# A change to a kernel

A Trainium2 kernel in Tile for eight cores. Each change is traced through the code before it is run; then its result is given, and at the end why.

## The reference

~~~python
import numpy as np
import jax
import jax.numpy as jnp
def _softmax(x, axis=-1):
    return jax.nn.softmax(x, axis=axis)
def _gelu(x):
    return jax.nn.gelu(x, approximate=True)
def _silu(x):
    return jax.nn.silu(x)
def _sigmoid(x):
    return jax.nn.sigmoid(x)
def _layernorm(x, axis=-1, eps=1e-05):
    m = jnp.mean(x, axis=axis, keepdims=True)
    v = jnp.var(x, axis=axis, keepdims=True)
    return (x - m) / jnp.sqrt(v + eps)
def _scatter_add(tgt, idx, src, axis=0):
    return tgt.at[idx].add(src)
def _segment_sum(src, seg, n):
    return jax.ops.segment_sum(src, seg, n)
kernel_name = 'mk_seq_postln_d1_jaxref_r8_bfee4a'
def setup_float32(seed: int=0):
    np.random.seed(seed)
    _w = jnp.asarray
    def _L0_attn_setup():
        import jax, jax.numpy as jnp
        import numpy as np
        B, L, D, H = (2, 256, 128, 16)
        C = D // H
        SCALE = 1.0 / np.sqrt(D).astype(np.float32)
        key = jax.random.key(0)
        ks = jax.random.split(key, 5)
        return {'x': jax.random.normal(ks[0], (B, L, D), dtype=jnp.float32), 'w_qkv': jax.random.normal(ks[1], (3 * D, D), dtype=jnp.float32) * (1.0 / np.sqrt(D)), 'b_qkv': jax.random.normal(ks[2], (3 * D,), dtype=jnp.float32) * 0.02, 'w_o': jax.random.normal(ks[3], (D, D), dtype=jnp.float32) * (1.0 / np.sqrt(D)), 'b_o': jax.random.normal(ks[4], (D,), dtype=jnp.float32) * 0.02}
    _L0_attn_in = _L0_attn_setup()
    def _L0_ffn_setup():
        import jax, jax.numpy as jnp
        import numpy as np
        NUM_EXPERTS = 8
        N_EMBD = 128
        D_FF = 4 * N_EMBD
        B, S = (4, 256)
        key = jax.random.key(0)
        ks = jax.random.split(key, 6)
        x = jax.random.normal(ks[0], (B, S, N_EMBD), dtype=jnp.float32)
        gate_w = jax.random.normal(ks[1], (N_EMBD, NUM_EXPERTS), dtype=jnp.float32) * 0.02
        w1 = jax.random.normal(ks[2], (NUM_EXPERTS, N_EMBD, D_FF), dtype=jnp.float32) * 0.02
        b1 = jnp.zeros((NUM_EXPERTS, D_FF), dtype=jnp.float32)
        w2 = jax.random.normal(ks[3], (NUM_EXPERTS, D_FF, N_EMBD), dtype=jnp.float32) * 0.02
        b2 = jnp.zeros((NUM_EXPERTS, N_EMBD), dtype=jnp.float32)
        return {'x': x, 'gate_w': gate_w, 'w1': w1, 'b1': b1, 'w2': w2, 'b2': b2}
    _L0_ffn_in = _L0_ffn_setup()
    _d = {'L0_attn_x': _L0_attn_in['x'], 'L0_attn_w_qkv': _L0_attn_in['w_qkv'], 'L0_attn_b_qkv': _L0_attn_in['b_qkv'], 'L0_attn_w_o': _L0_attn_in['w_o'], 'L0_attn_b_o': _L0_attn_in['b_o'], 'L0_ffn_gate_w': _L0_ffn_in['gate_w'], 'L0_ffn_w1': _L0_ffn_in['w1'], 'L0_ffn_b1': _L0_ffn_in['b1'], 'L0_ffn_w2': _L0_ffn_in['w2'], 'L0_ffn_b2': _L0_ffn_in['b2']}
    _x0 = _d['L0_attn_x']
    _d['L0_attn_x'] = jax.random.normal(jax.random.fold_in(jax.random.key(0), 1), (8, 512, 128), dtype=_x0.dtype)
    del _x0
    return _d
def reference_float32(L0_attn_x, L0_attn_w_qkv, L0_attn_b_qkv, L0_attn_w_o, L0_attn_b_o, L0_ffn_gate_w, L0_ffn_w1, L0_ffn_b1, L0_ffn_w2, L0_ffn_b2):
    def _L0_attn_ref(x, w_qkv, b_qkv, w_o, b_o):
        import jax, jax.numpy as jnp
        import numpy as np
        B, L, D, H = (2, 256, 128, 16)
        C = D // H
        SCALE = 1.0 / np.sqrt(D).astype(np.float32)
        b, l, d = x.shape
        h, c = (H, d // H)
        qkv = jnp.einsum('bld,ed->ble', x, w_qkv) + b_qkv
        q, k, v = jnp.split(qkv, 3, axis=-1)
        q = q.reshape(b, l, h, c)
        k = k.reshape(b, l, h, c)
        v = v.reshape(b, l, h, c)
        attn = jax.nn.softmax(jnp.einsum('blhc,bmhc->bhlm', q, k) * SCALE, axis=-1)
        heads = jnp.einsum('bhlm,bmhc->blhc', attn, v).reshape(b, l, d)
        return jnp.einsum('bld,ed->ble', heads, w_o) + b_o + x
    def _L0_ffn_ref(x, gate_w, w1, b1, w2, b2):
        import jax, jax.numpy as jnp
        import numpy as np
        NUM_EXPERTS = 8
        N_EMBD = 128
        D_FF = 4 * N_EMBD
        B, S = (4, 256)
        Bb, Ss, D = x.shape
        x_flat = x.reshape(-1, D)
        router_logits = x_flat @ gate_w
        router_probs = jax.nn.softmax(router_logits, axis=-1)
        expert_idx = jnp.argmax(router_probs, axis=-1)
        expert_w = jnp.take_along_axis(router_probs, expert_idx[:, None], axis=1)[:, 0]
        out = jnp.zeros_like(x_flat)
        for e in range(NUM_EXPERTS):
            h = jax.nn.gelu(x_flat @ w1[e] + b1[e], approximate=False)
            y = h @ w2[e] + b2[e]
            sel = expert_idx == e
            out = out + jnp.where(sel, expert_w, 0.0)[:, None] * y
        return out.reshape(Bb, Ss, D)
    x = L0_attn_x
    x = _layernorm(x + _L0_attn_ref(x, L0_attn_w_qkv, L0_attn_b_qkv, L0_attn_w_o, L0_attn_b_o), axis=-1)
    x = _layernorm(x + _L0_ffn_ref(x, L0_ffn_gate_w, L0_ffn_w1, L0_ffn_b1, L0_ffn_w2, L0_ffn_b2), axis=-1)
    return x
_drawn_inputs = setup_float32
def setup_float32(seed=0):
    import zlib
    import numpy as np
    out = dict(_drawn_inputs(seed))
    spreads = {'L0_ffn_b1': (0.0, 0.8), 'L0_ffn_b2': (0.0, 0.477)}
    factors = {'L0_attn_b_qkv': 4.89,
     'L0_attn_b_o': 5.421,
     'L0_ffn_gate_w': 3.068,
     'L0_ffn_w1': 6.179,
     'L0_ffn_w2': 5.617}
    for name, (base, spread) in spreads.items():
        noise = np.random.default_rng([zlib.crc32(name.encode()), seed]).standard_normal(out[name].shape)
        drawn = base * np.exp(spread * noise) if base else spread * noise
        out[name] = jnp.asarray(drawn.astype(out[name].dtype))
    for name, factor in factors.items():
        out[name] = (out[name] * factor).astype(out[name].dtype)
    return out
def setup_inputs():
    return {k: jnp.asarray(v).astype(jnp.bfloat16) for k, v in setup_float32(0).items()}
def reference(**inputs):
    out = reference_float32(**{k: v.astype(jnp.float32) for k, v in inputs.items()})
    return jax.tree.map(lambda v: v.astype(jnp.bfloat16), out)
~~~

## The kernel

This version passes the check below.

~~~python
import numpy as np
import concourse.bass as bass
import concourse.tile as tile
from concourse import mybir
from concourse.libnrt import get_dma_mask_from_physical, PhysicalAddress, ArmIdentity
BF = mybir.dt.bfloat16
F16 = mybir.dt.float16
F32 = mybir.dt.float32
I32 = mybir.dt.int32
U32 = mybir.dt.uint32
AF = mybir.ActivationFunctionType
OP = mybir.AluOpType
AX = mybir.AxisListType
ET = mybir.EngineType
SCALE = float(1.0 / np.sqrt(128.0))
EPS = 1e-5
CAP = 96
NS = 3
CAPB = 64
SAFE = 36.0
def input_shard_spec():
    return {"L0_attn_x": (("core_a", "core_b", "hbm"), None, None)}
def phys_of(arm, logical):
    for k in range(128):
        a = ArmIdentity(arm.node_id_4 * 128 + k, n=512 if arm.node_id_4 else 128)
        if a.logical == logical:
            return k
    raise AssertionError
def kernel(tc, ins, outs):
    nc = tc.nc
    out = outs[0]
    x = ins["L0_attn_x"]
    wqkv, bqkv = ins["L0_attn_w_qkv"], ins["L0_attn_b_qkv"]
    wo, bo = ins["L0_attn_w_o"], ins["L0_attn_b_o"]
    gw, w1, b1, w2, b2 = (ins["L0_ffn_" + k] for k in ("gate_w", "w1", "b1", "w2", "b2"))
    ar = np.arange(128)
    cf = np.zeros((128, 3 * 128 + 4 + 8 + 8 + 8 + 4), np.float32)
    cf[:, 0:128] = np.eye(128)
    cf[:, 128:256] = ar[:, None] < ar[None, :]
    cf[:, 256:384] = (ar[:, None] // 8) == (ar[None, :] // 8)
    for i in range(4):
        cf[:, 384 + i] = ((ar // 8) % 4 == i)
    for e in range(8):
        cf[:, 388 + e] = ar + CAP * e
        cf[0, 396 + e] = CAP * e
        cf[0, 404 + e] = CAPB * e
    for b in range(4):
        cf[:, 412 + b] = ar + 128 * b
    cf_d = nc.inline_tensor(cf, name="constf")
    from contextlib import ExitStack
    with ExitStack() as st:
        P1 = st.enter_context(tc.tile_pool(name="p1", bufs=1))
        PW = st.enter_context(tc.tile_pool(name="pw", bufs=3))
        PP = st.enter_context(tc.tile_pool(name="pp", bufs=8))
        psS = st.enter_context(tc.tile_pool(name="psS", bufs=2, space=bass.MemoryType.PSUM))
        psN = st.enter_context(tc.tile_pool(name="psN", bufs=2, space=bass.MemoryType.PSUM))
        psM = st.enter_context(tc.tile_pool(name="psM", bufs=2, space=bass.MemoryType.PSUM))
        nc.scalar.preload_act_table_set("natural_log_exp_and_others")
        def T(shape, dt, name):
            return P1.tile(shape, dt, name=name)
        x_sb = T([128, 4, 128], BF, "x_sb")
        nc.sync.dma_start(out=x_sb[:], in_=x[0].rearrange("(p t) d -> p t d", p=128))
        wq_sb = T([128, 3, 128], BF, "wq_sb")
        nc.scalar.dma_start(out=wq_sb[:], in_=wqkv[:, :].rearrange("(t p) d -> p t d", p=128))
        bq_sb = T([128, 3], BF, "bq_sb")
        nc.sync.dma_start(out=bq_sb[:], in_=bqkv[:].rearrange("(t p) -> p t", p=128))
        cst = T([128, 416], F32, "cst")
        nc.sync.dma_start(out=cst[:], in_=cf_d[:, :])
        wo_sb = T([128, 128], BF, "wo_sb")
        nc.sync.dma_start(out=wo_sb[:], in_=wo[:, :])
        gw_sb = T([128, 8], BF, "gw_sb")
        nc.sync.dma_start(out=gw_sb[:], in_=gw[:, :])
        bo_sb = T([128, 1], BF, "bo_sb")
        nc.sync.dma_start(out=bo_sb[:], in_=bo[:].rearrange("(e o) -> e o", o=1))
        w1_sb = T([128, 8, 512], BF, "w1_sb")
        w10 = T([128, 8, 512], BF, "w10")
        nc.sync.dma_start(out=w1_sb[:], in_=w1[:, :, :].rearrange("e p f -> p e f"))
        nc.sync.dma_start(out=w10[:], in_=w1[:, 0:1, :].rearrange("e o f -> o e f").broadcast_to([128, 8, 512]))
        w1p = T([128, 8, 512], BF, "w1p")
        w2_sb = T([128, 8, 4, 128], BF, "w2_sb")
        b2_sb = T([8, 128], BF, "b2_sb")
        b2B = T([128, 4, 128], BF, "b2B")
        ysb = T([128, 8, 128], BF, "ysb")
        iof = T([128, 128], F32, "iof")
        idb = T([128, 128], BF, "idb")
        z32 = T([128, 512], BF, "z32")
        onz = T([128, 4, 32], BF, "onz")
        vz = T([128, 4, 4, 128], BF, "vz")
        mhalf = T([128, 3], F32, "mhalf")
        ebase = T([128, 8], F32, "ebase")
        onesb = T([128, 128], BF, "onesb")
        ones16 = T([128, 128], F16, "ones16")
        onesA = T([128, 128], F16, "onesA")
        eid = T([128, NS, 128], F16, "eid")
        onr = T([128, 128], BF, "onr")
        iota8 = T([128, 8], U32, "iota8")
        iosl = T([128, 8 * CAP], F16, "iosl")
        sid = T([128, 8, 128], F16, "sid")
        sidB = T([128, 4, 128], F16, "sidB")
        posB = T([128, 128], F16, "posB")
        lands = [T([128, 8, 2, 128], BF, f"land{k}") for k in range(2)]
        bqf = T([128, 3], F32, "bqf")
        bm0 = T([128, 1], F32, "bm0")
        def transp(dst, srcs, copy, pool=None, tag="m"):
            ps = (pool or psM).tile([128, 512], BF, name="ps_t", tag=tag)
            for n, s in enumerate(srcs):
                nc.tensor.transpose(ps[:, n * 128:(n + 1) * 128], s, idb[:])
            copy(dst, ps[:, 0:128 * len(srcs)])
        x1b = T([128, 5, 128], BF, "x1b")
        xT = T([128, 512], BF, "xT")
        wT = T([128, 384], BF, "wT")
        qT = T([128, 512], BF, "qT")
        kT = T([128, 512], BF, "kT")
        kTm = T([128, 4, 512], BF, "kTm")
        with tc.manual_schedule(engines={ET.Activation, ET.PE, ET.DVE, ET.Pool}):
            nc.gpsimd.iota(iof[:], pattern=[[1, 128]], base=0, channel_multiplier=-1, allow_small_or_imprecise_dtypes=True)
            nc.vector.memset(z32[:], 0.0)
            nc.vector.tensor_scalar(idb[:], iof[:], 0.0, None, op0=OP.is_equal)
            warm = psS.tile([128, 2, 512], F32, name="S")
            def warm_up(n, w):
                for _ in range(n):
                    nc.tensor.matmul(warm[:, 0, 0:w], lhsT=z32[:, 0:128], rhs=z32[:, 0:w], start=True, stop=True)
            warm_up(4, 512)
            nc.gpsimd.memset(vz[:].rearrange("p a b c -> p (a b c)").bitcast(U32), 0)
            nc.gpsimd.tensor_copy(bqf[:], bq_sb[:])
            nc.vector.memset(onz[:], 0.0)
            for i in range(4):
                nc.vector.memset(onz[:, i, 8 * i:8 * i + 8], 1.0)
            nc.vector.memset(mhalf[:], -0.5)
            nc.vector.memset(ebase[:], float(np.e))
            nc.vector.memset(onesb[:], 1.0)
            nc.vector.memset(ones16[:], 1.0)
            nc.vector.memset(x1b[:, :, 0:1], 1.0)
            nc.vector.memset(onr[:], 0.0)
            nc.vector.memset(onesA[:], 1.0)
            nc.vector.memset(onesA[:, CAP:CAP + 1], 0.0)
            nc.vector.memset(eid[:], 0.0)
            nc.vector.memset(onr[0:1, :], 1.0)
            nc.vector.memset(onr[32:33, :], 1.0)
            nc.gpsimd.tensor_tensor(bm0[:], bqf[:, 1:2], cst[:, 384:385], op=OP.mult)
            transp(xT[:], [x_sb[:, t, :] for t in range(4)], nc.vector.tensor_copy, psN, "nd")
            warm_up(1, 256)
            transp(wT[:, 128:256], [wq_sb[:, 1, :]], nc.scalar.copy)
            transp(wT[:, 0:128], [wq_sb[:, 0, :]], nc.scalar.copy, psN, "nd")
            warm_up(2, 256)
            psk = [psM.tile([128, 256], F32, name="ps_k0", tag="m") for _ in range(2)]
            for h in range(2):
                nc.tensor.matmul(psk[h][:], lhsT=wT[:, 128:256], rhs=xT[:, 256 * h:256 * h + 256], start=True, stop=True)
            psq = psN.tile([128, 512], F32, name="ps_q", tag="nd")
            nc.tensor.matmul(psq[:], lhsT=wT[:, 0:128], rhs=xT[:], start=True, stop=True)
            warm_up(4, 256)
            nc.vector.tensor_scalar(kTm[:, 0, 0:256], psk[0][:], bqf[:, 1:2], cst[:, 384:385], op0=OP.add, op1=OP.mult)
            nc.scalar.activation(kTm[:, 0, 256:512], psk[1][:], AF.Identity, bias=bm0[:], scale=cst[:, 384:385])
            nc.scalar.activation(qT[:, 0:128], psq[:, 0:128], AF.Identity, bias=bqf[:, 0:1])
            for h in range(2):
                nc.vector.tensor_scalar(kT[:, 256 * h:256 * h + 256], psk[h][:], bqf[:, 1:2], None, op0=OP.add)
            transp(wT[:, 256:384], [wq_sb[:, 2, :]], nc.vector.tensor_copy, psN, "nd")
        nc.sync.dma_start(out=w2_sb[:], in_=w2[:, :, :].rearrange("e (c p) d -> p e c d", p=128))
        nc.sync.dma_start(out=b2_sb[:], in_=b2[:, :])
        nc.sync.dma_start(out=ysb[CAP:CAP + 1], in_=b2[:, :].rearrange("(o e) d -> o e d", o=1))
        for k in range(2):
            nc.sync.dma_start(out=b2B[64 * k:64 * k + 64],
                              in_=b2[:, :].rearrange("(o e k) d -> o e k d", o=1, k=2)[:, :, k].broadcast_to([64, 4, 128]))
        def keep_warm(nd, n, first=False):
            for k in range(n):
                nc.tensor.matmul(nd[:, 256:512], lhsT=z32[:, 0:128], rhs=z32[:, 0:256], start=first, stop=first,
                                 skip_group_check=True)
        def v_proj():
            psv = psM.tile([128, 512], F32, name="ps_v", tag="m")
            for mc in range(4):
                sl = slice(mc * 128, (mc + 1) * 128)
                nc.tensor.matmul(psv[:, sl], lhsT=xT[:, sl], rhs=wT[:, 256:384], start=True, stop=True)
            nc.vector.tensor_scalar(kTm[:, 1, :], kT[:], cst[:, 385:386], None, op0=OP.mult)
            for i in range(4):
                src = psv[:].rearrange("p (m j c) -> p m j c", m=4, j=4)[:, :, :, 8 * i:8 * i + 8]
                dst = vz[:, i].rearrange("p m (j c) -> p m j c", j=4)[:, :, :, 8 * i:8 * i + 8]
                nc.vector.tensor_copy(dst, src)
                if i < 2:
                    nc.vector.tensor_scalar(kTm[:, i + 2, :], kT[:], cst[:, 386 + i:387 + i], None, op0=OP.mult)
            nc.vector.tensor_scalar(qT[:, 128:512], psq[:, 128:512], bqf[:, 0:1], None, op0=OP.add)
        WG = T([128, 136], BF, "WG")
        WGl = T([128, 8], BF, "WGl")
        XG = T([128, 136], BF, "XG")
        brow = T([128, 136], BF, "brow")
        gwf = T([128, 8], F32, "gwf")
        gwh = T([128, 8], BF, "gwh")
        gwl = T([128, 8], BF, "gwl")
        XGl = T([128, 8], BF, "XGl")
        trib = T([128, 128], BF, "trib")
        blkb = T([128, 128], BF, "blkb")
        id16 = T([128, 128], F16, "id16")
        baser = T([128, 2, 8], BF, "baser")
        flag = T([128, 1], I32, "flag")
        fb = T([128, 1], F32, "fb")
        sq = T([128, 2, 512], BF, "sq")
        mm = T([128, 2], F32, "mm")
        bd = T([128, 1], F32, "bd")
        def pool_w1(es):
            for e in es:
                nc.gpsimd.tensor_tensor(w1p[:, e, :], w1_sb[:, e, :], w10[:, e, :], op=OP.subtract)
        def pool_a():
            nc.gpsimd.memset(brow[:], 0.0)
            nc.gpsimd.tensor_scalar(XG[:, 0:128], cst[:, 0:128], 2.0, None, op0=OP.mult)
            nc.gpsimd.iota(iota8[:], pattern=[[1, 8]], base=0, channel_multiplier=0, allow_small_or_imprecise_dtypes=True)
            nc.gpsimd.iota(iosl[:], pattern=[[1, 8 * CAP]], base=0, channel_multiplier=0, allow_small_or_imprecise_dtypes=True)
            nc.gpsimd.iota(sid[:], pattern=[[CAP, 8], [0, 128]], base=0, channel_multiplier=1, allow_small_or_imprecise_dtypes=True)
            nc.gpsimd.iota(sid[CAP:CAP + 1], pattern=[[1, 8], [0, 128]], base=0, channel_multiplier=0, allow_small_or_imprecise_dtypes=True)
            nc.gpsimd.iota(sidB[:], pattern=[[128, 4], [0, 128]], base=0, channel_multiplier=1, allow_small_or_imprecise_dtypes=True)
            nc.gpsimd.tensor_copy(trib[:], cst[:, 128:256])
            nc.gpsimd.tensor_copy(baser[:].rearrange("p a b -> p (a b)"), cst[:, 396:412])
            nc.gpsimd.tensor_copy(id16[:], cst[:, 0:128])
            nc.gpsimd.tensor_copy(blkb[:], cst[:, 256:384])
            nc.gpsimd.tensor_tensor(sq[:, 0, :], qT[:], qT[:], op=OP.mult)
            nc.gpsimd.tensor_tensor(sq[:, 1, :], kT[:], kT[:], op=OP.mult)
            pool_w1(range(5))
        def pool_b():
            pool_w1(range(5, 8))
            nc.sync.dma_start(out=w1p[0:1], in_=b1[:, :].rearrange("(o e) f -> o e f", o=1))
        def pool_c():
            for ld in lands:
                nc.gpsimd.memset(ld[:].rearrange("p a b c -> p (a b c)").bitcast(U32), 0)
        def derived_a():
            transp(WG[:, 0:128], [wo_sb[:]], nc.vector.tensor_copy)
            psg = psM.tile([128, 8], F32, name="ps_gm", tag="m")
            nc.tensor.matmul(psg[:], lhsT=onesb[:], rhs=gw_sb[:], start=True, stop=True)
            nc.vector.scalar_tensor_tensor(gwf[:], psg[:], -1.0 / 128, gw_sb[:], op0=OP.mult, op1=OP.add)
            nc.vector.tensor_copy(gwh[:], gwf[:])
            nc.vector.tensor_tensor(gwl[:], gwf[:], gwh[:], op=OP.subtract)
            nc.vector.tensor_scalar(XG[:, 128:136], gwh[:], 2.0, None, op0=OP.mult)
            nc.vector.tensor_scalar(XGl[:], gwl[:], 2.0, None, op0=OP.mult)
        def derived_b():
            psg = psM.tile([128, 8], F32, name="ps_wg", tag="m")
            nc.tensor.matmul(psg[:], lhsT=wo_sb[:], rhs=gwh[:], start=True, stop=False)
            nc.tensor.matmul(psg[:], lhsT=wo_sb[:], rhs=gwl[:], start=False, stop=True)
            nc.vector.tensor_copy(WG[:, 128:136], psg[:])
            nc.vector.tensor_tensor(WGl[:], psg[:], WG[:, 128:136], op=OP.subtract)
        def derived_c():
            psb = psM.tile([1, 136], F32, name="ps_br", tag="m")
            kw = dict(skip_group_check=True)
            nc.tensor.matmul(psb[:, 0:128], lhsT=bo_sb[:], rhs=idb[:], start=True, stop=False, **kw)
            nc.tensor.matmul(psb[:, 128:136], lhsT=bo_sb[:], rhs=gwh[:], start=False, stop=False, **kw)
            nc.tensor.matmul(psb[:, 128:136], lhsT=bo_sb[:], rhs=gwl[:], start=False, stop=False, **kw)
            nc.tensor.matmul(psb[:, 128:136], lhsT=bq_sb[:, 2:3], rhs=WGl[:], start=False, stop=False, **kw)
            nc.tensor.matmul(psb[:], lhsT=bq_sb[:, 2:3], rhs=WG[:], start=False, stop=True, **kw)
            nc.vector.tensor_copy(brow[0:1, :], psb[:])
            nc.vector.tensor_tensor(brow[32:33, :], psb[:], brow[0:1, :], op=OP.subtract)
        def guard(n):
            ps = psM.tile([128, 512], F32, name="ps_bd", tag="m")
            nc.tensor.matmul(ps[:], lhsT=blkb[:], rhs=sq[:, n, :], start=True, stop=True)
            nc.vector.tensor_reduce(mm[:, n:n + 1], ps[:], axis=AX.X, op=OP.max)
            if n == 1:
                nc.vector.tensor_tensor(bd[:], mm[:, 0:1], mm[:, 1:2], op=OP.mult)
        def guard_diag():
            db = T([128, 128], BF, "db")
            nc.vector.tensor_scalar(db[:], idb[:], bd[:], None, op0=OP.mult)
            return db
        def guard_flag(db):
            ps2 = psM.tile([128, 128], F32, name="ps_bd2", tag="m")
            nc.tensor.matmul(ps2[:], lhsT=onesb[:], rhs=db[:], start=True, stop=True)
            bm = T([128, 1], F32, "bm")
            nc.vector.tensor_reduce(bm[:], ps2[:], axis=AX.X, op=OP.max)
            nc.vector.tensor_scalar(fb[:], bm[:], (SAFE / SCALE) ** 2, None, op0=OP.is_gt)
        headsT = T([128, 512], BF, "headsT")
        x1 = T([128, 5, 128], F32, "x1")
        pw_ = T([128, 5], F32, "pw_")
        oh = T([128, 5, 8], BF, "oh")
        yos = [T([128, 2, 128], BF, f"yo{k}") for k in range(2)]
        yf = T([128, 4, 128], BF, "yf")
        perm = T([128, NS, 8 * CAP], BF, "perm")
        posT = T([128, NS * 128], F16, "posT")
        permB = T([128, 512], BF, "permB")
        permTB = T([128, 4, 128], BF, "permTB")
        xsB = T([128, 512], BF, "xsB")
        ysB = T([128, 4, 128], BF, "ysB")
        def qk(u):
            c, i, jp = u // 8, (u // 2) % 4, u % 2
            S = psS.tile([128, 2, 512], F32, name="S")
            for mc in range(4):
                for hh in range(2):
                    r = slice(32 * (2 * jp + hh), 32 * (2 * jp + hh) + 32)
                    nc.tensor.matmul(S[:, hh, mc * 128:(mc + 1) * 128], lhsT=kTm[r, i, mc * 128:(mc + 1) * 128],
                                     rhs=qT[r, c * 128:(c + 1) * 128], start=True, stop=True,
                                     tile_position=(32 * (2 * jp + hh), 0))
            pt = PP.tile([128, 2, 512], BF, name="pt")
            nc.scalar.activation(pt[:], S[:], AF.Exp, scale=SCALE)
            return pt
        def av(nd, i, pts):
            kw = dict(skip_group_check=True)
            for mc in range(4):
                for dn in range(2):
                    for j in range(4):
                        r = slice(32 * j, 32 * j + 32)
                        nc.tensor.matmul(nd[r, dn * 128:(dn + 1) * 128],
                                         lhsT=onz[:, i, :] if dn else vz[:, i, mc, r],
                                         rhs=pts[j // 2][:, j % 2, mc * 128:(mc + 1) * 128],
                                         start=(i == 0 and mc == 0 and dn == 0), stop=(i == 3 and mc == 3),
                                         tile_position=(0, 32 * j), **kw)
        def norm_rc(nd):
            rc = PW.tile([128, 128], F32, name="rc")
            nc.vector.reciprocal(rc[:], nd[:, 128:256])
            return rc
        def norm_mul(t, nd, rc):
            nc.vector.tensor_tensor(headsT[:, t * 128:(t + 1) * 128], nd[:, 0:128], rc[:], op=OP.mult)
        def z_x(t, pz, xt=None):
            xt = xT[:, t * 128:(t + 1) * 128] if xt is None else xt
            kw = dict(skip_group_check=True)
            nc.tensor.matmul(pz[:], lhsT=xt, rhs=XG[:], start=True, stop=False, **kw)
            nc.tensor.matmul(pz[:, 128:136], lhsT=xt, rhs=XGl[:], start=False, stop=False, **kw)
            nc.tensor.matmul(pz[:], lhsT=onr[:], rhs=brow[:], start=False, stop=False, **kw)
        def z_h(t, pz, ht=None):
            ht = headsT[:, t * 128:(t + 1) * 128] if ht is None else ht
            kw = dict(skip_group_check=True)
            nc.tensor.matmul(pz[:, 128:136], lhsT=ht, rhs=WGl[:], start=False, stop=False, **kw)
            nc.tensor.matmul(pz[:], lhsT=ht, rhs=WG[:], start=False, stop=True, **kw)
        def z_mm(t, xt=None, ht=None):
            pz = psM.tile([128, 136], F32, name="ps_z", tag="m")
            z_x(t, pz, xt)
            z_h(t, pz, ht)
            return pz
        def ln_stats(src, mv=None, rs=None):
            bs = PW.tile([128, 6], F32, name="bs")
            nc.vector.bn_stats(bs[:], src)
            mv = PW.tile([128, 2], F32, name="mv") if mv is None else mv
            nc.vector.bn_aggr(mv[:], bs[:])
            ve = PW.tile([128, 1], F32, name="ve")
            nc.vector.tensor_scalar(ve[:], mv[:, 1:2], EPS, None, op0=OP.add)
            rs = PW.tile([128, 1], F32, name="rs") if rs is None else rs
            nc.gpsimd.tensor_tensor(rs[:], ve[:], mhalf[:, 0:1], op=OP.pow)
            return mv, rs
        def onehot(t, pz):
            L = pz[:, 128:136]
            mx = PW.tile([128, 8], F32, name="mx")
            nc.vector.max(mx[:], L)
            yield
            ix = PW.tile([128, 8], U32, name="ix")
            nc.vector.max_index(ix[:], mx[:], L)
            yield
            nc.vector.tensor_tensor(oh[:, t, :], iota8[:], ix[:, 0:1].broadcast_to([128, 8]), op=OP.is_equal)
            if t < NS:
                nc.vector.tensor_copy(eid[:, t, CAP:CAP + 1], ix[:, 0:1])
            yield L, mx
        def x1_out(t, pz, mv, rs, which):
            dst, lo = (x1b, 1) if which == 0 else (x1, 0)
            nc.vector.tensor_scalar(dst[:, t, lo:128], pz[:, lo:128], mv[:, 0:1], rs[:], op0=OP.subtract, op1=OP.mult)
        def prob_pow(L, mx, rs):
            Ls = PW.tile([128, 8], F32, name="Ls")
            nc.vector.tensor_scalar(Ls[:], L, mx[:, 0:1], rs[:], op0=OP.subtract, op1=OP.mult)
            ex = PW.tile([128, 8], F32, name="ex")
            nc.gpsimd.tensor_tensor(ex[:], ebase[:], Ls[:], op=OP.pow)
            return ex
        def prob_red(ex):
            sm = PW.tile([128, 1], F32, name="sm")
            nc.vector.reduce_sum(sm[:], ex[:], axis=AX.X)
            return sm
        def prob_rcp(t, sm):
            nc.vector.reciprocal(pw_[:, t:t + 1], sm[:])
        def prob_sum(t, ex):
            prob_rcp(t, prob_red(ex))
        def stats_onehot(t, pz):
            o = onehot(t, pz)
            next(o)
            bs = PW.tile([128, 6], F32, name="bs")
            nc.vector.bn_stats(bs[:], pz[:, 0:128])
            next(o)
            mv = PW.tile([128, 2], F32, name="mv")
            nc.vector.bn_aggr(mv[:], bs[:])
            L, mx = next(o)
            ve = PW.tile([128, 1], F32, name="ve")
            nc.vector.tensor_scalar(ve[:], mv[:, 1:2], EPS, None, op0=OP.add)
            rs = PW.tile([128, 1], F32, name="rs")
            nc.gpsimd.tensor_tensor(rs[:], ve[:], mhalf[:, 0:1], op=OP.pow)
            return mv, rs, L, mx
        def post_dve(t, pz):
            mv, rs, L, mx = stats_onehot(t, pz)
            x1_out(t, pz, mv, rs, 0)
            x1_out(t, pz, mv, rs, 1)
            return prob_pow(L, mx, rs)
        def rank_mm(t):
            pk = psM.tile([128, 8], F32, name="ps_k", tag="m")
            nc.tensor.matmul(pk[:], lhsT=onr[:], rhs=baser[:, t // NS, :], start=True, stop=False)
            for tt in range(t % NS):
                nc.tensor.matmul(pk[:], lhsT=onesb[:], rhs=oh[:, tt, :], start=False, stop=False)
            nc.tensor.matmul(pk[:], lhsT=trib[:], rhs=oh[:, t, :], start=False, stop=True)
            return pk
        def rank_dve(t, pk, mid=None):
            jk = PW.tile([128, 8], F32, name="jk")
            pos = PW.tile([128, 1], F32, name="pos")
            nc.vector.scalar_tensor_tensor(jk[:], pk[:], 1.0, oh[:, t, :], op0=OP.mult, op1=OP.mult, accum_out=pos[:])
            if t < NS:
                nc.vector.tensor_scalar(perm[:, t, :], iosl[:], pos[:], None, op0=OP.is_equal)
            else:
                nc.vector.tensor_scalar(permB[:], iosl[:, 0:512], pos[:], None, op0=OP.is_equal)
                mid()
            dp = PW.tile([128, 128], F16, name="dp")
            nc.vector.tensor_scalar(dp[:], id16[:], pos[:], None, op0=OP.mult)
            return dp
        def pos_mm(t, dp, pp=None):
            if pp is None:
                pp = psM.tile([128, 144], F32, name="ps_p", tag="m")[:]
            nc.tensor.matmul(pp[:, 0:128], lhsT=(onesA if t < NS else ones16)[:], rhs=dp[:], start=True, stop=t >= NS)
            if t < NS:
                nc.tensor.matmul(pp[:, 0:128], lhsT=eid[:, t, :], rhs=id16[:], start=False, stop=True)
            return pp
        def pos_bc(t, pp):
            sl = slice(t * 128, (t + 1) * 128)
            nc.vector.tensor_copy(posT[:, sl], pp[:, 0:128])
        def build_permT(t, e0=0, e1=8):
            sl = slice(128 * t, 128 * t + 128)
            pb = posT[0:CAP + 1, sl].rearrange("p (o n) -> p o n", o=1).broadcast_to([CAP + 1, e1 - e0, 128])
            nc.vector.tensor_tensor(permT[0:CAP + 1, e0:e1, sl], pb, sid[0:CAP + 1, e0:e1], op=OP.is_equal)
        xs = T([128, 8 * CAP], BF, "xs")
        permT = T([128, 8, NS * 128], BF, "permT")
        H = 4 * CAP
        def gather_mm(h, ps, ts):
            for t in ts:
                nc.tensor.matmul(ps[:], lhsT=x1b[:, t, :], rhs=perm[:, t, h * H:(h + 1) * H],
                                 start=(t == 0), stop=(t == NS - 1))
        def gather_ev(h, ps, copy):
            copy(xs[:, h * H:(h + 1) * H], ps[:])
        def count_mm(ps):
            for t in range(4):
                o = 128 + 8 * (t // NS)
                nc.tensor.matmul(ps[:, o:o + 8], lhsT=onesb[:], rhs=oh[:, t, :], start=(t in (0, NS)), stop=(t in (NS - 1, 3)),
                                 skip_group_check=True)
        def overflow_dve(ps):
            cm = PW.tile([128, 2], F32, name="cm")
            nc.vector.tensor_reduce(cm[:], ps[:, 128:144].rearrange("p (a b) -> p a b", a=2), axis=AX.X, op=OP.max)
            fb2 = PW.tile([128, 1], F32, name="fb2")
            def over_a():
                nc.vector.tensor_scalar(fb2[:], cm[:, 0:1], float(CAP), fb[:], op0=OP.is_gt, op1=OP.max)
            def over_b():
                nc.vector.tensor_scalar(flag[:], cm[:, 1:2], float(CAPB), fb2[:], op0=OP.is_gt, op1=OP.max)
            return over_a, over_b
        def gather_b():
            ps = psM.tile([128, 512], F32, name="ps_g", tag="m")
            nc.tensor.matmul(ps[:], lhsT=x1b[:, 3, :], rhs=permB[:], start=True, stop=True)
            for k in range(2):
                sl = slice(256 * k, 256 * k + 256)
                nc.vector.tensor_copy(xsB[:, sl], ps[:, sl])
        def permT_b(pp, over):
            nc.vector.tensor_copy(posB[:], pp[:, 0:128])
            over[0]()
            pb = posB[:].rearrange("p (o n) -> p o n", o=1).broadcast_to([128, 4, 128])
            nc.vector.tensor_tensor(permTB[:], pb, sidB[:], op=OP.is_equal)
            over[1]()
        def ffn1_b(k):
            S = psS.tile([128, 2, 512], F32, name="S")
            for e in range(4):
                for c in range(4):
                    o = (e % 2) * 256 + c * 64
                    nc.tensor.matmul(S[:, e // 2, o:o + 64], lhsT=w1p[:, 4 * k + e, c * 128:(c + 1) * 128],
                                     rhs=xsB[:, (4 * k + e) * 64:(4 * k + e) * 64 + 64], start=True, stop=True)
            h = PP.tile([128, 2, 512], BF, name="pt")
            nc.scalar.activation(h[:], S[:], AF.Gelu)
            return h
        def ffn2_b_mm(ps, k, h):
            for e in range(4):
                q = 64 * (e % 2)
                for c in range(4):
                    o = (e % 2) * 256 + c * 64
                    nc.tensor.matmul(ps[q:q + 64, e // 2, :], lhsT=h[:, e // 2, o:o + 64],
                                     rhs=w2_sb[:, 4 * k + e, c, :], start=(c == 0), stop=(c == 3),
                                     tile_position=(0, q), skip_group_check=True)
        def ffn2_b_ev(ps, k):
            nc.scalar.copy(ysB[:, 2 * k:2 * k + 2, :], ps[:])
        def combine_b_mm(ps, rhs, first):
            for b in range(4):
                nc.tensor.matmul(ps, lhsT=permTB[:, b, :], rhs=rhs[:, b, :], start=(first and b == 0),
                                 stop=(not first and b == 3))
        hs = T([128, 8, 4, CAP], BF, "hs")
        def ffn1_sparse(e2):
            S = psS.tile([128, 2, 512], F32, name="S")
            for k in range(2):
                e = 2 * e2 + k
                for c in range(4):
                    nc.tensor.matmul(S[:, k, c * CAP:(c + 1) * CAP], lhsT=w1p[:, e, c * 128:(c + 1) * 128],
                                     rhs=xs[:, e * CAP:(e + 1) * CAP], start=True, stop=True)
            nc.scalar.activation(hs[:, 2 * e2:2 * e2 + 2].rearrange("p a b c -> p a (b c)"), S[:, :, 0:4 * CAP], AF.Gelu)
        def ffn2_sparse_mm(ps, e0, es):
            for e in es:
                for c in range(4):
                    nc.tensor.matmul(ps[0:CAP, e - e0, :], lhsT=hs[:, e, c, :], rhs=w2_sb[:, e, c, :],
                                     start=(c == 0), stop=(c == 3), skip_group_check=True)
        def ffn2_sparse_ev(ps, e0, n, copy):
            copy(ysb[0:CAP, e0:e0 + n, :], ps[0:CAP])
        def combine_mm(t, ps):
            for e in range(8):
                nc.tensor.matmul(ps, lhsT=permT[0:CAP + 1, e, t * 128:(t + 1) * 128], rhs=ysb[0:CAP + 1, e, :],
                                 start=(e == 0), stop=(e == 7))
            return ps
        accs = T([128, 4, 128], F32, "accs")
        mvs = T([128, 4, 2], F32, "mvs")
        rss = T([128, 4], F32, "rss")
        ves = T([128, 4], F32, "ves")
        def combine_acc(t, ps):
            nc.vector.scalar_tensor_tensor(accs[:, t, :], ps, pw_[:, t:t + 1], x1[:, t, :], op0=OP.mult, op1=OP.add)
        bss = [T([128, 6], F32, f"bs{t}") for t in range(4)]
        def ln_bn(t):
            nc.vector.bn_stats(bss[t][:], accs[:, t, :])
        def ln_ve(t0):
            for t in (t0, t0 + 1):
                nc.vector.bn_aggr(mvs[:, t, :], bss[t][:])
            nc.vector.tensor_scalar(ves[:, t0:t0 + 2], mvs[:, t0:t0 + 2, 1], EPS, None, op0=OP.add)
        def ln_pow(t0):
            nc.gpsimd.tensor_tensor(rss[:, t0:t0 + 2], ves[:, t0:t0 + 2], mhalf[:, 0:2], op=OP.pow)
        def final_out(t):
            nc.vector.tensor_scalar(yos[t // 2][:, t % 2, :], accs[:, t, :], mvs[:, t, 0:1], rss[:, t:t + 1],
                                    op0=OP.subtract, op1=OP.mult)
        nms = T([128, 4], F32, "nms")
        def final_nm(t):
            nc.vector.scalar_tensor_tensor(nms[:, t:t + 1], mvs[:, t, 0:1], -1.0, rss[:, t:t + 1], op0=OP.mult, op1=OP.mult)
        def final_act(t):
            nc.scalar.activation(yos[t // 2][:, t % 2, :], accs[:, t, :], AF.Identity, bias=nms[:, t:t + 1], scale=rss[:, t:t + 1])
        x1T = T([128, 128], BF, "x1T")
        def x1_transpose(t):
            ps = psM.tile([128, 128], BF, name="ps_xt", tag="m")
            nc.tensor.transpose(ps[:], x1b[:, t, :], idb[:])
            nc.vector.tensor_copy(x1T[:], ps[:])
        def ffn1_dense(e2):
            S = psS.tile([128, 2, 512], F32, name="S")
            for k in range(2):
                e = e2 * 2 + k
                for c in range(4):
                    nc.tensor.matmul(S[:, k, c * 128:(c + 1) * 128], lhsT=w1p[:, e, c * 128:(c + 1) * 128],
                                     rhs=x1T[:], start=True, stop=True)
            h = PP.tile([128, 2, 512], BF, name="pt")
            nc.scalar.activation(h[:], S[:], AF.Gelu)
            return h
        def dense_init(t):
            G = PW.tile([128, 8], F32, name="G")
            nc.vector.tensor_scalar(G[:], oh[:, t, :], pw_[:, t:t + 1], None, op0=OP.mult)
            psg = psM.tile([8, 128], F32, name="ps_gt", tag="m")
            nc.tensor.transpose(psg[:], G[:], cst[:, 0:128])
            GT = PW.tile([8, 128], BF, name="GT")
            nc.vector.tensor_copy(GT[:], psg[:])
            psb = psM.tile([128, 128], F32, name="ps_b", tag="m")
            nc.tensor.matmul(psb[:], lhsT=GT[:], rhs=b2_sb[:], start=True, stop=True)
            acc = PW.tile([128, 128], F32, name="acc_d")
            nc.vector.tensor_tensor(acc[:], psb[:], x1[:, t, :], op=OP.add)
            return G, acc
        def ffn2_dense_mm(e2, h):
            psy = psM.tile([128, 2, 128], F32, name="ps_y", tag="m")
            for k in range(2):
                for c in range(4):
                    nc.tensor.matmul(psy[:, k, :], lhsT=h[:, k, c * 128:(c + 1) * 128], rhs=w2_sb[:, 2 * e2 + k, c, :],
                                     start=(c == 0), stop=(c == 3))
            return psy
        def ffn2_dense_acc(e2, psy, G, acc):
            for k in range(2):
                e = 2 * e2 + k
                nc.vector.scalar_tensor_tensor(acc[:], psy[:, k, :], G[:, e:e + 1], acc[:], op0=OP.mult, op1=OP.add)
        def ffn2_dense(e2, h, G, acc):
            ffn2_dense_acc(e2, ffn2_dense_mm(e2, h), G, acc)
        def exact_tile(t):
            qf = T([128, 128], BF, "qf")
            nc.vector.tensor_copy(qf[:], qT[:, bass.ds(t * 128, 128)])
            xf = T([128, 128], BF, "xf")
            nc.vector.tensor_copy(xf[:], xT[:, bass.ds(t * 128, 128)])
            ph = psM.tile([128, 128], F32, name="ps_h", tag="m")
            for j in range(4):
                for i in range(4):
                    r = slice(32 * j, 32 * j + 32)
                    d0 = 32 * j + 8 * i
                    S = psS.tile([128, 2, 512], F32, name="S")
                    nc.tensor.matmul(S[:, 0, :], lhsT=qf[r, :], rhs=kTm[r, i, :], start=True, stop=True,
                                     tile_position=(32 * j, 0))
                    m = PW.tile([128, 1], F32, name="em")
                    nc.vector.reduce_max(m[:], S[:, 0, :], axis=AX.X)
                    nm = PW.tile([128, 1], F32, name="enm")
                    nc.vector.tensor_scalar(nm[:], m[:], -SCALE, None, op0=OP.mult)
                    pe = PP.tile([128, 2, 512], BF, name="pt")
                    dn = PW.tile([128, 1], F32, name="edn")
                    nc.scalar.activation(pe[:, 0, :], S[:, 0, :], AF.Exp, bias=nm[:], scale=SCALE, accum_out=dn[:])
                    rd = PW.tile([128, 1], F32, name="erd")
                    nc.vector.reciprocal(rd[:], dn[:])
                    nc.vector.tensor_scalar(pe[:, 0, :], pe[:, 0, :], rd[:], None, op0=OP.mult)
                    pst = psM.tile([128, 512], BF, name="ps_et", tag="m")
                    for mc in range(4):
                        nc.tensor.transpose(pst[:, mc * 128:(mc + 1) * 128], pe[:, 0, mc * 128:(mc + 1) * 128], idb[:])
                    nc.vector.tensor_copy(pe[:, 1, :], pst[:])
                    for mc in range(4):
                        nc.tensor.matmul(ph[:, d0:d0 + 8], lhsT=pe[:, 1, mc * 128:(mc + 1) * 128],
                                         rhs=vz[:, i, mc, d0:d0 + 8], start=(mc == 0), stop=(mc == 3))
            hb = PW.tile([128, 128], BF, name="hb")
            nc.vector.tensor_copy(hb[:], ph[:])
            hf = T([128, 128], BF, "hf")
            transp(hf[:], [hb[:]], nc.vector.tensor_copy)
            prob_sum(4, post_dve(4, z_mm(4, xf[:], hf[:])))
            x1_transpose(4)
            G, acc = dense_init(4)
            for e2 in range(4):
                ffn2_dense(e2, ffn1_dense(e2), G, acc)
            mv, rs = ln_stats(acc[:])
            yt = T([128, 128], BF, "yt")
            nc.vector.tensor_scalar(yt[:], acc[:], mv[:, 0:1], rs[:], op0=OP.subtract, op1=OP.mult)
            nc.vector.tensor_copy(yf[:, bass.ds(t, 1), :].rearrange("p o d -> p (o d)"), yt[:])
            nc.vector.tensor_copy(accs[:, bass.ds(t, 1), :].rearrange("p o d -> p (o d)"), acc[:])
            nc.vector.tensor_copy(mvs[:, bass.ds(t, 1), :].rearrange("p o d -> p (o d)"), mv[:])
            vt = PW.tile([128, 1], F32, name="vt")
            nc.vector.tensor_scalar(vt[:], mv[:, 1:2], EPS, None, op0=OP.add)
            nc.gpsimd.tensor_copy(ves[:, bass.ds(t, 1)], vt[:])
        def exact_all():
            with tc.For_i(0, 4, 1) as t:
                exact_tile(t)
            nc.gpsimd.tensor_copy(yos[0][:], yf[:, 0:2, :])
        with tc.manual_schedule(engines={ET.Activation, ET.PE, ET.DVE, ET.Pool}):
            nds, ex, dp = {}, {}, {}
            def new_nd(c):
                nds[c] = psN.tile([128, 512], F32, name="nd", tag="nd")
                return nds[c]
            pts = {0: qk(0), 1: qk(1)}
            v_proj()
            pool_a()
            keep_warm(new_nd(0), 6, True)
            def attn_qk(u):
                if u < 32:
                    pts[u] = qk(u)
            def attn_av(P):
                c, i = P // 4, P % 4
                av(nds[c], i, (pts.pop(2 * P), pts.pop(2 * P + 1)))
            warm_n = {0: 4, 3: 1, 4: 1, 5: 0, 7: 0, 8: 1, 12: 1, 13: 0, 14: 0}
            for P in range(15):
                c, i = P // 4 - 1, P % 4
                attn_qk(2 * P + 2)
                if i == 0 and P > 0:
                    new_nd(P // 4)
                if P == 2:
                    derived_b()
                if P == 3:
                    derived_c()
                if P in (5, 7):
                    guard((P - 5) // 2)
                if P == 9:
                    guard_flag(db)
                if c >= 0 and i == 2:
                    dp[c] = rank_dve(c, rank_mm(c))
                    if c < 2:
                        prob_sum(c, ex[c])
                if c >= 0 and i == 3:
                    pos_bc(c, pos_mm(c, dp[c]))
                if P == 13:
                    g0 = psN.tile([128, H], F32, name="ps_g0", tag="nd")
                    gather_mm(0, g0, (0, 1))
                keep_warm(nds[P // 4], warm_n.get(P, 2), i == 0)
                attn_qk(2 * P + 3)
                if P == 14:
                    build_permT(1)
                    g1 = psM.tile([128, H], F32, name="ps_g", tag="m")
                    gather_mm(1, g1, (0, 1))
                attn_av(P)
                if P == 0:
                    derived_a()
                if i == 3:
                    norm_mul(P // 4, nds[P // 4], norm_rc(nds[P // 4]))
                if c >= 0 and i == 0:
                    ex[c] = post_dve(c, z_mm(c))
                    if c == 0:
                        pool_b()
                    if c == 1:
                        pool_c()
                if P == 9:
                    build_permT(0)
                if P == 7:
                    db = guard_diag()
            nc.scalar.preload_act_table_set("gelu_and_others")
            gather_mm(0, g0, (2,))
            attn_av(15)
            gather_ev(0, g0, nc.vector.tensor_copy)
            prob_sum(2, ex[2])
            rc3 = norm_rc(nds[3])
            gather_mm(1, g1, (2,))
            gather_ev(1, g1, nc.scalar.copy)
            ffn1_sparse(0)
            pp2 = pos_mm(2, dp[2])
            norm_mul(3, nds[3], rc3)
            pos_bc(2, pp2)
            build_permT(2, 0, 4)
            pz = psN.tile([128, 136], F32, name="ps_z3", tag="nd")
            z_x(3, pz)
            ffn1_sparse(1)
            z_h(3, pz)
            mv, rs, L, mx = stats_onehot(3, pz)
            ys0 = psN.tile([128, 4, 128], F32, name="ps_ys", tag="nd")
            ffn1_sparse(2)
            ffn2_sparse_mm(ys0, 0, (0,))
            ffn1_sparse(3)
            dpB = rank_dve(3, rank_mm(3), lambda: x1_out(3, pz, mv, rs, 0))
            ffn2_sparse_mm(ys0, 0, (1, 2, 3))
            ffn2_sparse_ev(ys0, 0, 4, nc.scalar.copy)
            sy = psS.tile([128, 2, 512], F32, name="S")
            ys1 = sy[:, 0, 0:256].rearrange("p (a b) -> p a b", a=2)
            ffn2_sparse_mm(ys1, 4, (4,))
            ex3 = prob_pow(L, mx, rs)
            gather_b()
            ffn2_sparse_mm(ys1, 4, (5,))
            ffn2_sparse_ev(ys1, 4, 2, nc.scalar.copy)
            ys2 = psM.tile([128, 2, 128], F32, name="ps_ys", tag="m")
            ffn2_sparse_mm(ys2, 6, (6, 7))
            ffn2_sparse_ev(ys2, 6, 2, nc.scalar.copy)
            build_permT(2, 4, 8)
            pp = pos_mm(3, dpB, sy[:, 1, 0:144])
            count_mm(pp)
            permT_b(pp, overflow_dve(pp))
            hB = [ffn1_b(0)]
            x1_out(3, pz, mv, rs, 1)
            hB.append(ffn1_b(1))
            c0 = combine_mm(0, psM.tile([128, 128], F32, name="ps_c0", tag="m")[:])
            combine_acc(0, c0)
            sm = prob_red(ex3)
            c3 = psS.tile([128, 2, 512], F32, name="S")[:, 0, 0:128]
            y3a = psN.tile([128, 2, 128], F32, name="ps_y3a", tag="nd")
            c1 = combine_mm(1, psN.tile([128, 128], F32, name="ps_cb", tag="nd")[:])
            ln_bn(0)
            combine_acc(1, c1)
            prob_rcp(3, sm)
            combine_b_mm(c3, b2B, True)
            ffn2_b_mm(y3a, 0, hB[0])
            ffn2_b_ev(y3a, 0)
            y3b = psM.tile([128, 2, 128], F32, name="ps_y3", tag="m")
            ffn2_b_mm(y3b, 1, hB[1])
            ffn2_b_ev(y3b, 1)
            ln_bn(1)
            ln_ve(0)
            ln_pow(0)
            c2 = combine_mm(2, psN.tile([128, 128], F32, name="ps_cb", tag="nd")[:])
            combine_b_mm(c3, ysB, False)
            for t in (1, 0):
                final_nm(t)
                final_act(t)
            combine_acc(2, c2)
            combine_acc(3, c3)
            ln_bn(2)
            ln_bn(3)
            ln_ve(2)
            rv = nc.values_load(flag[0:1, 0:1], min_val=0, max_val=1, skip_runtime_bounds_check_because="0 or 1 by is_gt")
            with tc.If(rv > 0, preferred_fallthrough_block=False):
                exact_all()
        with tc.collective(replica_groups=[list(range(8))], shared_outs=[ld[:] for ld in lands], sems=2) as cc:
            def send(k):
                for arm in tc.SwitchCoreId([ET.Pool], n=128):
                    rank = arm.logical % 8
                    base = arm.logical - rank
                    root = phys_of(arm, base)
                    if rank != 0:
                        pa = PhysicalAddress.from_phys(root)
                        cc.remote_dma(lands[k][:, rank], yos[k][:], remote_sem=cc.sems[k], pid=pa.pnc, routing_id=pa.rid,
                                      dma_engine_mask=get_dma_mask_from_physical(int(arm) % 128, root))
                    elif k == 0:
                        cc.wait_entry_barrier(synchronizes=[ld[:] for ld in lands])
                    else:
                        inc = 0
                        for r in range(1, 8):
                            inc += bin(get_dma_mask_from_physical(phys_of(arm, base + r), int(arm) % 128)).count("1")
                        for j in range(2):
                            cc.wait_inc(cc.sems[j], inc, acquire=[lands[j][:]])
            send(0)
            with tc.manual_schedule(engines={ET.DVE, ET.Pool}):
                ln_pow(2)
                final_out(3)
                final_out(2)
            send(1)
        ov = out[:, :, :].rearrange("r (p t) d -> p r t d", p=128)
        nc.sync.dma_start(out=ov[:, 0, 0:2], in_=yos[0][:])
        nc.sync.dma_start(out=ov[:, 0, 2:4], in_=yos[1][:])
        nc.scalar.dma_start(out=ov[:, 1:8, 0:2], in_=lands[0][:, 1:8])
        nc.sync.dma_start(out=ov[:, 1:8, 2:4], in_=lands[1][:, 1:8])
~~~

## The check

Each version is built for the chip and then run in the instruction-level simulator with its race detector on. The run must end, and the outputs must be finite and agree with the reference within bounds. A version can fail by a data race, a semaphore race, a deadlock, NaN or inf, wrong values, a read of memory that it has not written, or a refusal by the build. The simulator fills memory that was never written with NaN and refuses most reads of bytes that still belong to an earlier tile. Tile gives a tile its slot at its first write; tiles of one tag take their slots in the order in which the code first writes them, while other ready work may be reordered; a deadlock over slots is found when the kernel is built.

## Change 1, to the kernel above

~~~diff
--- before.py
+++ after.py
@@ -618,7 +618,7 @@
             def attn_av(P):
                 c, i = P // 4, P % 4
                 av(nds[c], i, (pts.pop(2 * P), pts.pop(2 * P + 1)))
-            warm_n = {0: 4, 3: 1, 4: 1, 5: 0, 7: 0, 8: 1, 12: 1, 13: 0, 14: 0}
+            warm_n = {0: 4, 3: 1, 4: 0, 5: 1, 6: 2, 7: 1, 8: 0, 9: 1, 10: 2, 11: 1, 12: 0, 13: 1, 14: 0}
             for P in range(15):
                 c, i = P // 4 - 1, P % 4
                 attn_qk(2 * P + 2)
@@ -628,9 +628,9 @@
                     derived_b()
                 if P == 3:
                     derived_c()
-                if P in (5, 7):
-                    guard((P - 5) // 2)
-                if P == 9:
+                if P in (5, 9):
+                    guard((P - 5) // 4)
+                if P == 11:
                     guard_flag(db)
                 if c >= 0 and i == 2:
                     dp[c] = rank_dve(c, rank_mm(c))
@@ -641,6 +641,9 @@
                 if P == 13:
                     g0 = psN.tile([128, H], F32, name="ps_g0", tag="nd")
                     gather_mm(0, g0, (0, 1))
+                if c >= 0 and i == 0:
+                    pz = psM.tile([128, 136], F32, name="ps_z", tag="m")
+                    z_x(c, pz)
                 keep_warm(nds[P // 4], warm_n.get(P, 2), i == 0)
                 attn_qk(2 * P + 3)
                 if P == 14:
@@ -653,14 +656,15 @@
                 if i == 3:
                     norm_mul(P // 4, nds[P // 4], norm_rc(nds[P // 4]))
                 if c >= 0 and i == 0:
-                    ex[c] = post_dve(c, z_mm(c))
+                    z_h(c, pz)
+                    ex[c] = post_dve(c, pz)
                     if c == 0:
                         pool_b()
                     if c == 1:
                         pool_c()
                 if P == 9:
                     build_permT(0)
-                if P == 7:
+                if P == 9:
                     db = guard_diag()
             nc.scalar.preload_act_table_set("gelu_and_others")
             gather_mm(0, g0, (2,))
~~~

### Trace

1. The hunks in order.
 - Hunk 1: the `warm_n` table, which feeds `keep_warm(nds[P // 4], warm_n.get(P, 2), i == 0)`. It touches columns 256:512 of each `nd` tile (psN, tag "nd", two slots).
 - Hunk 2: `guard` moves from P 5 and 7 to 5 and 9, and `guard_flag(db)` from 9 to 11 (psM, tag "m", two slots; `mm`, `bd`, `db`, `fb`).
 - Hunk 3: at i == 0 with c >= 0 (P 4, 8, 12), `pz` (psM, 136 fp32 columns) is created and `z_x(c, pz)` issued before `keep_warm`.
 - Hunk 4: `z_mm(c)` becomes `z_h(c, pz)` plus `post_dve(c, pz)`, and `guard_diag` moves from P 7 to 9.

2. Counts from the new table: P=0 gives 4, P=1 and 2 give the default 2, P=3 gives 1, P=4 gives 0, then 1, 2, 1, 0, 1, 2, 1, 0, 1, 0. The zeros at P=4, 8 and 12 fall exactly where `first` is True. So `nds[1]`, `nds[2]` and `nds[3]` never receive a `keep_warm` with `start=True`. `nds[0]` still does, from `keep_warm(new_nd(0), 6, True)` and the P=0 call.

3. Does the later non-starting warm-up add onto stale PSUM? Take `nds[1]`. Its first write is now `av(nds[1], 0, ...)` at P=4. There `start=(i == 0 and mc == 0 and dn == 0)` is true for j = 0, 1, 2, 3, each writing a 32-partition range `r`. The Trainium skill's PSUM page states that a first matmul clears the written bits of the whole 2 KiB bank on the quadrants it writes. The four starts therefore clear the bits of columns 256:512 on all 128 partitions. At P=5 one `keep_warm` with start=False meets clear bits and overwrites with zeros; at P=6 it adds zeros to zeros. The same holds for `nds[2]` (P=9, 10, 11) and `nds[3]` (P=13).

4. Does `av` itself lean on the removed start? Its dn=1 writes to columns 128:256 have start=False, and their bits are cleared by the dn=0 write of the same j, which the loop order `for dn in range(2): for j in range(4)` places earlier. MATMULs complete in program order on TensorE. The dropped warm-up only ever wrote 256:512, and the bits of 0:256 are cleared by `av`'s own starts, so 0:256 never depended on it. The DVE reads are `nd[:, 128:256]` and `nd[:, 0:128]`; nothing reads the warm columns. Numerator and denominator are unchanged.

5. Slots of tag "nd". The first write of `nds[1]` shifts from `keep_warm` to `av` within the same P=4. No other "nd" tile is first written in between, because `pz` uses psM. At P=12 `nds[3]` is first written by `av(12)`; `g0` follows at P=13. That order matches the code, and `g0` needs the slot of `nds[2]`, whose last readers are `norm_rc` and `norm_mul` at P=11. No wait points forwards.

6. Is `z_x` now ahead of its inputs? At P=4 it reads `xT` (loaded before the loop), `XG` (0:128 by Pool in `pool_a`, 128:136 by DVE in `derived_a` at P=0), `XGl` (same), `onr` (memset early) and `brow`. `brow` is zeroed in `pool_a`, and rows 0 and 32 are written by `derived_c` at P=3, in code before P=4. All writers precede the read under the same names, so Tile's read-after-write waits cover them. TensorE now waits for those DVE copies earlier than it did. They depend on the `psb` matmuls of P=3, which sit ahead in the PE queue, so that wait ends.

7. Does anything disturb the open group in `pz`? Between `z_x` and `z_h` at P=4, PE issues no warm-up, then `qk(11)`, whose S is in psS, and `av` into `nds[1]` in psN. PSUM tiles are padded to a bank, so no foreign start clears the bits of `pz`. `z_h` uses start=False throughout and ends with the full-width `WG` matmul, stop=True. The order of additions equals that of `z_mm`: XG, XGl, onr/brow, WGl, WG. `headsT` of tile c comes from `norm_mul` at P=3, 7 or 11, before `z_h`.

8. Could `pz`, held longer, starve psM? Sequence of psM tiles at P=2 to 7: `ps_wg`, `ps_br`, `ps_z`(0) at P=4, guard 0 at P=5, `ps_k` at P=6, `ps_p` at P=7. P=8 has `ps_z`(1), P=9 guard 1, P=10 `ps_k`, P=11 `ps_bd2` then `ps_p`, P=12 `ps_z`(2), P=14 `ps_k` then `g1`. No psM tile is first written between any `z_x` and its `z_h`: the guards are at 5 and 9, `guard_flag` at 11, and `g1` at 14. At P=4 the slot comes from `ps_wg`, whose DVE readers are in `derived_b`, before anything DVE must do for P=4. At P=12 the slot comes from `ps_bd2`, which is read by `tensor_reduce` in P=11. Each release needs only earlier work.

9. Guard chain. `guard((P - 5) // 4)` gives n=0 at P=5 and n=1 at P=9, so `mm[:, 0:1]` then `mm[:, 1:2]` are written, and `bd` is formed at n=1. At the end of P=9 `db = guard_diag()` reads `bd` on DVE after that write. At P=11 `guard_flag(db)` reads it, and the Python name exists by then. `fb` is written at P=11 and first read in `over_a`, after the loop. `sq` comes from `pool_a`. Neither `mm`, `bd` nor `db` is rewritten elsewhere. This chain is complete.

10. Neighbours on DVE at P=9: guard 1's reduce and multiply come first, then `build_permT(0)` using `posT` from P=7, then the diag. At P=11 the order is reduce, `fb`, then `pos_bc(1)`. `dp[1]` from P=10 rotates in PW (three slots under its own tag) and is consumed by `pos_mm` at P=11, so no PW tile outlives its rotation. The later `pz = psN.tile(...)` rebinds the name after the loop, and the lambda in `rank_dve(3, ...)` runs with that tile. `z_mm` remains for `exact_tile`.

11. Operands are of kinds already legal: bf16 SBUF sources, fp32 PSUM output of 136 columns within one bank. SBUF does not grow.

12. Weighing: no fault was found. The riskiest new access is the start=False `keep_warm` onto never-started columns of `nds[1..3]`; the line closing it is `start=(i == 0 and mc == 0 and dn == 0)`, which clears all four quadrants of the bank. Second is `z_x` split from `z_h`, closed by the absence of any psM tile between them. The forecast is that the version passes.

Verdict before the run: it passes the check (chance of passing: 93 in 100).

### Result

The version passed the check.

## Why change 1 passed

A near version produced NaN or inf:

~~~text
concourse.bass_interp.WorkerFailure: Worker process crashed during simulation: 1 (exit code 1), 2 (exit code 1), 3 (exit code 1), 4 (exit code 1), 5 (exit code 1), 6 (exit code 1), 7 (exit code 1), 8 (exit code 1)
Worker 1 raised bass_rust.NonfiniteError: rc_857 has 4096 nonfinite elements, 25%
(The other workers' errors are in this exception's `raised`, and on stderr.)
~~~

From that version to this one:

~~~diff
--- before.py
+++ after.py
@@ -645,5 +645,5 @@
                     pz = psM.tile([128, 136], F32, name="ps_z", tag="m")
                     z_x(c, pz)
-                keep_warm(nds[P // 4], warm_n.get(P, 2), i == (1 if c >= 0 else 0))
+                keep_warm(nds[P // 4], warm_n.get(P, 2), i == 0)
                 attn_qk(2 * P + 3)
                 if P == 14:
~~~

The place most easily broken is the group in `nds[1]` to `nds[3]`, now that `warm_n` is 0 at P=4, 8 and 12, so no `keep_warm` with start=True runs on those tiles. Their warm-ups at P=5, 9 and 13 fall after `av` has written the i=0 sums. `i == 0` in the call makes `first` False there, so those matmuls clear no bits. The bits were already cleared by `av` itself: `start=(i == 0 and mc == 0 and dn == 0)` covers all four quadrants. The rule, from the Trainium skill's PSUM page, is that a start clears the written bits of the whole 2 KiB bank, whichever columns are written.

The near version passed True at i=1 for c >= 0. At P=5, 9 and 13, `warm_n` gives one such matmul. It clears the bits of columns 0:256 too, so the next `av` overwrites the i=0 sums. `onz[:, i, :]` holds ones only in columns 8i to 8i+8, so the i=0 denominators of 8 rows in every 32 become zeros and `reciprocal` yields nonfinite values. That is 32 of 128 rows times 128 columns: 4096, 25%, as the message says. `rc_857` is likely the `rc` of `nds[1]`. On a chip neither version was run here.

The trace in hindsight. The forecast was right. Step 3 decided it: it found that the first `keep_warm` on `nds[1]` to `nds[3]` now comes after `av`, with start=False, and closed it with the start term of `av`. Step 4 added that the dn=1 columns rely on the same clears. The near version's message bears out that whole-bank clear, since a start on columns 256:512 wiped the bits of 0:256. The pass settles, in the build and the simulator only, the slot order of steps 5 and 8, the open `pz` group of step 7 and the guard chain of step 9. No step rested on left-out lines.

To carry over. When warm-up matmuls share a PSUM bank with an accumulation group and their counts change, check for every tile which matmul there is issued first and that, on each quadrant, no matmul issued after the group's own first one carries start=True, since a start clears the bits of the whole bank on the quadrants it writes.
